# Reworking the group-norm tail for image 0: centring before the inverse deviation arrives, quarter stores, and a new scale and shift chain for the other images

A Trainium2 kernel in raw Bass, reviewed for correctness before it was run.

## The reference

~~~python
import numpy as np
import jax
import jax.numpy as jnp
def _softmax(x, axis=-1):
    return jax.nn.softmax(x, axis=axis)
def _gelu(x):
    return jax.nn.gelu(x, approximate=True)
def _silu(x):
    return jax.nn.silu(x)
def _sigmoid(x):
    return jax.nn.sigmoid(x)
def _layernorm(x, axis=-1, eps=1e-05):
    m = jnp.mean(x, axis=axis, keepdims=True)
    v = jnp.var(x, axis=axis, keepdims=True)
    return (x - m) / jnp.sqrt(v + eps)
def _scatter_add(tgt, idx, src, axis=0):
    return tgt.at[idx].add(src)
def _segment_sum(src, seg, n):
    return jax.ops.segment_sum(src, seg, n)
kernel_name = 'mk_conv_seq_d2_conv_nchw256_r2_9fb0ec'
def setup_inputs(seed: int=0):
    np.random.seed(seed)
    _w = jnp.asarray
    def _rec_inputs():
        import jax
        import jax.numpy as jnp
        _gk = jax.random.key(seed)
        x = 7.22e-05 + 1 * jax.random.normal(jax.random.fold_in(_gk, 1), (8, 128, 32, 32), jnp.float32)
        return x
    x = _rec_inputs()
    def _L0_conv_setup():
        import jax, jax.numpy as jnp
        import numpy as np
        C = 128
        C_BAR = C // 8
        key = jax.random.key(seed)
        ks = jax.random.split(key, 8)
        B, H, W = (8, 32, 32)
        s = lambda fan_in: 1.0 / np.sqrt(fan_in)
        x = jax.random.normal(ks[0], (B, C, H, W), dtype=jnp.float32)
        Wf = jax.random.normal(ks[1], (C_BAR, C), dtype=jnp.float32) * s(C)
        bf = jax.random.normal(ks[2], (C_BAR,), dtype=jnp.float32) * 0.01
        Wg = jax.random.normal(ks[3], (C_BAR, C), dtype=jnp.float32) * s(C)
        bg = jax.random.normal(ks[4], (C_BAR,), dtype=jnp.float32) * 0.01
        Wh = jax.random.normal(ks[5], (C, C), dtype=jnp.float32) * s(C)
        bh = jax.random.normal(ks[6], (C,), dtype=jnp.float32) * 0.01
        gamma = jnp.full((1,), 0.5, dtype=jnp.float32)
        return {'x': x, 'Wf': Wf, 'bf': bf, 'Wg': Wg, 'bg': bg, 'Wh': Wh, 'bh': bh, 'gamma': gamma}
    _L0_conv_all = _L0_conv_setup()
    _L0_conv_in = {k: v for k, v in _L0_conv_all.items() if k in ('Wf', 'bf', 'Wg', 'bg', 'Wh', 'bh', 'gamma')}
    del _L0_conv_all
    def _L1_conv_setup():
        import jax, jax.numpy as jnp
        import numpy as np
        NUM_GROUPS = 32
        NUM_FEATURES = 128
        EPS = 1e-05
        key = jax.random.key(seed)
        x = jax.random.normal(key, (32, NUM_FEATURES, 32, 32), dtype=jnp.float32)
        gamma = jnp.ones((NUM_FEATURES,), jnp.float32)
        beta = jnp.zeros((NUM_FEATURES,), jnp.float32)
        return {'x': x, 'gamma': gamma, 'beta': beta}
    _L1_conv_all = _L1_conv_setup()
    _L1_conv_in = {k: v for k, v in _L1_conv_all.items() if k in ('gamma', 'beta')}
    del _L1_conv_all
    return {'x': x, 'L0_conv_Wf': _L0_conv_in['Wf'], 'L0_conv_bf': _L0_conv_in['bf'], 'L0_conv_Wg': _L0_conv_in['Wg'], 'L0_conv_bg': _L0_conv_in['bg'], 'L0_conv_Wh': _L0_conv_in['Wh'], 'L0_conv_bh': _L0_conv_in['bh'], 'L0_conv_gamma': _L0_conv_in['gamma'], 'L1_conv_gamma': _L1_conv_in['gamma'], 'L1_conv_beta': _L1_conv_in['beta']}
def reference(x, L0_conv_Wf, L0_conv_bf, L0_conv_Wg, L0_conv_bg, L0_conv_Wh, L0_conv_bh, L0_conv_gamma, L1_conv_gamma, L1_conv_beta):
    import jax
    import jax.numpy as jnp
    def _L0_conv_ref(x, Wf, bf, Wg, bg, Wh, bh, gamma):
        import jax, jax.numpy as jnp
        import numpy as np
        C = 128
        C_BAR = C // 8
        B, Cc, H, W = x.shape
        N = H * W
        xf = x.reshape(B, Cc, N)
        x_f = jnp.einsum('oc,bcn->bon', Wf, xf) + bf[None, :, None]
        x_g = jnp.einsum('oc,bcn->bon', Wg, xf) + bg[None, :, None]
        x_h = jnp.einsum('oc,bcn->bon', Wh, xf) + bh[None, :, None]
        s = jnp.einsum('bci,bcj->bij', x_f, x_g)
        beta = jax.nn.softmax(s, axis=-1)
        o = jnp.einsum('bci,bij->bcj', x_h, beta).reshape(B, Cc, H, W)
        return x + gamma[0] * o
    def _L1_conv_ref(x, gamma, beta):
        import jax, jax.numpy as jnp
        import numpy as np
        NUM_GROUPS = 32
        NUM_FEATURES = 128
        EPS = 1e-05
        B, C, H, W = x.shape
        k = NUM_FEATURES // NUM_GROUPS
        x_flat = x.reshape(B, C, H * W)
        nrm = jnp.linalg.norm(x_flat, axis=2, keepdims=True)
        x_n = x_flat / jnp.maximum(nrm, 1e-12)
        cos = jnp.einsum('bcn,bdn->cd', x_n, x_n) / B
        _, idx = jax.lax.top_k(-jnp.abs(cos).T, k)
        s = x.sum(axis=(2, 3))
        sq = (x * x).sum(axis=(2, 3))
        gs = s + s[:, idx[:, 1:]].sum(axis=-1)
        gsq = sq + sq[:, idx[:, 1:]].sum(axis=-1)
        N = k * H * W
        mean = gs / N
        var = gsq / N - mean * mean
        inv = jax.lax.rsqrt(var + EPS)
        x_hat = (x - mean[:, :, None, None]) * inv[:, :, None, None]
        return gamma[None, :, None, None] * x_hat + beta[None, :, None, None]
    def _gn(v, G=32, eps=1e-05):
        B_, C_, H_, W_ = v.shape
        g = v.reshape(B_, G, C_ // G, H_, W_)
        m = jnp.mean(g, axis=(2, 3, 4), keepdims=True)
        s = jnp.var(g, axis=(2, 3, 4), keepdims=True)
        return ((g - m) / jnp.sqrt(s + eps)).reshape(v.shape)
    def _ln_c(v, eps=1e-06):
        m = jnp.mean(v, axis=1, keepdims=True)
        s = jnp.var(v, axis=1, keepdims=True)
        return (v - m) / jnp.sqrt(s + eps)
    def _ln_t(v, eps=1e-05):
        m = jnp.mean(v, axis=-1, keepdims=True)
        s = jnp.var(v, axis=-1, keepdims=True)
        return (v - m) / jnp.sqrt(s + eps)
    def _to_tokens(v):
        B_, C_, H_, W_ = v.shape
        return v.reshape(B_, C_, H_ * W_).transpose(0, 2, 1)
    def _from_tokens(t, like):
        B_, C_, H_, W_ = like.shape
        return t.transpose(0, 2, 1).reshape(B_, C_, H_, W_)
    x = _L0_conv_ref(x, L0_conv_Wf, L0_conv_bf, L0_conv_Wg, L0_conv_bg, L0_conv_Wh, L0_conv_bh, L0_conv_gamma)
    x = _L1_conv_ref(x, L1_conv_gamma, L1_conv_beta)
    return x
_drawn_inputs = setup_inputs
def setup_inputs(seed=0):
    import zlib
    import numpy as np
    out = dict(_drawn_inputs(seed))
    spreads = {'L1_conv_gamma': (1.0, 0.2), 'L1_conv_beta': (0.0, 0.1)}
    factors = {'L0_conv_bf': 5.102, 'L0_conv_bg': 8.0, 'L0_conv_bh': 3.777}
    for name, (base, spread) in spreads.items():
        noise = np.random.default_rng([zlib.crc32(name.encode()), seed]).standard_normal(out[name].shape)
        drawn = base * np.exp(spread * noise) if base else spread * noise
        out[name] = jnp.asarray(drawn.astype(out[name].dtype))
    for name, factor in factors.items():
        out[name] = (out[name] * factor).astype(out[name].dtype)
    return out
~~~

## The kernel before

This version passed the check below.

~~~python
from contextlib import ExitStack
import numpy as np
import concourse.bass as bass
from concourse import mybir
F32 = mybir.dt.float32
F32R = mybir.dt.float32r
BF16 = mybir.dt.bfloat16
U32 = mybir.dt.uint32
ALU = mybir.AluOpType
ACT = mybir.ActivationFunctionType
AX_X = mybir.AxisListType.X
P = 128
BANK = 512
AHEAD = 4
PROBS = 6
PARTS = 5
PARTNERS = 3
NORM_FLOOR = 1e-12
GN_EPS = 1e-5
WARM_UPS = 8
WFG, BFG, NMASK, GAMMA, GNG, GNB, WHT = 0, 128, 129, 130, 131, 132, 133
BH, IDENT, IOTA, WIDE = WHT + 128, WHT + 256, WHT + 384, WHT + 512
WHOLE_FIRST = (0, 1, 2, 3, 4, 5, 6, 7)
WHOLE_LATER = (1, 4)
WHOLE_LAST = (1, 3, 5, 6)
SCORED_FIRST = (3, 5, 6, 7, 9, 10, 11, 12)
def build(nc, x, wide, out):
    B, C, N = x.shape
    T = N // P
    H = N // BANK
    KP = 4 * 16
    TH = T // H
    L = B - 1
    TILES = T * B
    assert C == P and H == 2 and T == 8 and B >= 3
    def is_split(n):
        return n % T not in (WHOLE_FIRST if n < T else WHOLE_LATER if n < T * L else WHOLE_LAST)
    SPLIT_TILES = [n for n in range(TILES) if is_split(n)]
    split_at = {n: i for i, n in enumerate(SPLIT_TILES)}
    def scored_by(n):
        return SCORED_FIRST[max(n, 0)] if n < T else min(n + AHEAD + 1, TILES)
    def handled(n, lag):
        if n < T:
            return range(scored_by(n - 1), scored_by(n))
        return range(scored_by(max(n - 1 - lag, T - 1)), scored_by(max(n - lag, T - 1)))
    def due(n, first, later):
        def through(k):
            return min(k + (first if k < T else later) + 1, TILES)
        return range(through(n - 1), through(n))
    with ExitStack() as ctx:
        def sb(name, shape, dt=F32):
            return ctx.enter_context(nc.sbuf_tensor(name, shape, dt))
        def ps(name, shape):
            return ctx.enter_context(nc.psum_tensor(name, shape, F32))
        def sem(name):
            return ctx.enter_context(nc.semaphore(name))
        xy = sb("xy", [P, B, N])
        wd = sb("wd", [P, WIDE])
        warm = sb("warm", [P, BANK], BF16)
        low_bias = sb("low_bias", [P, 1])
        fg_neg = sb("fg_neg", [P, N], F32R)
        fg_parts = [sb(f"fg_parts{i}", [P, N], F32R) for i in range(2)]
        g_rows = [sb(f"g_rows{i}", [P, N], F32R) for i in range(2)]
        values = [sb(f"values{i}", [P, T, P]) for i in range(2)]
        probs = [sb(f"probs{i}", [P, N]) for i in range(PROBS)]
        vnorm = [sb(f"vnorm{i}", [P, P]) for i in range(T)]
        probs_high = [sb(f"probs_high{i}", [P, N], F32R) for i in range(PARTS)]
        probs_low = [sb(f"probs_low{i}", [P, N], F32R) for i in range(PARTS)]
        v_high = [sb(f"v_high{i}", [P, P], F32R) for i in range(T)]
        v_low = [sb(f"v_low{i}", [P, P], F32R) for i in range(T)]
        nmax = sb("nmax", [P, T])
        rsum = sb("rsum", [P, T])
        rinv = sb("rinv", [P, T])
        v_sums = sb("v_sums", [P, T])
        squares = sb("squares", [P, N])
        yT = sb("yT", [P, T, 2 * P], F32R)
        gram_high = sb("gram_high", [P, P])
        gram_rows = sb("gram_rows", [P, P])
        sums = sb("sums", [P, H, B])
        last_sq = sb("last_sq", [P, H])
        stats = sb("stats", [P, 2 * B])
        nsq = sb("nsq", [P, B])
        rnorm = sb("rnorm", [P, B])
        mhalf = sb("mhalf", [P, B])
        cos = sb("cos", [P, P])
        half_cos = sb("half_cos", [P, P])
        others = sb("others", [P, P])
        y_turned = sb("y_turned", [P, T, P])
        nabs = sb("nabs", [P, P])
        top = sb("top", [P, 8])
        top_at = sb("top_at", [P, 8], U32)
        partner = sb("partner", [P, PARTNERS, P], BF16)
        ident_b = sb("ident_b", [P, P], BF16)
        memberT = sb("memberT", [P, P])
        shares = sb("shares", [P, 2 * B])
        mean = sb("mean", [P, B])
        msq = sb("msq", [P, B])
        var = sb("var", [P, B])
        inv = sb("inv", [P, B])
        scl = sb("scl", [P, B])
        msc = sb("msc", [P, B])
        minv = sb("minv", [P, B])
        shf = sb("shf", [P, B])
        s_ps = [ps(f"s_ps{i}", [P, N]) for i in range(2)]
        o_ps = ps("o_ps", [P, N])
        w_ps = ps("w_ps", [P, N])
        head_in = [sem("head_in0"), sem("head_in1")]
        x_in = [None] + [sem(f"x_in{b}") for b in range(1, B)]
        table_in = sem("table_in")
        wfg_in = sem("wfg_in")
        const_in = sem("const_in")
        warm_set = sem("warm_set")
        halves_set = sem("halves_set")
        zeros_set = sem("zeros_set")
        bias_ready = sem("bias_ready")
        fg_proj = sem("fg_proj")
        neg_ready = sem("neg_ready")
        parts_ready = sem("parts_ready")
        g_head = sem("g_head")
        g_moved = [sem("g_moved0"), sem("g_moved1")]
        v_proj = sem("v_proj")
        v_ready = sem("v_ready")
        scores = sem("scores")
        max_ready = sem("max_ready")
        exp_done = sem("exp_done")
        rinv_ready = sem("rinv_ready")
        high_ready = sem("high_ready")
        low_ready = sem("low_ready")
        vh_ready = sem("vh_ready")
        vl_ready = sem("vl_ready")
        vn_ready = sem("vn_ready")
        first_half = sem("first_half")
        attended = sem("attended")
        y_ready = sem("y_ready")
        sq_ready = sem("sq_ready")
        sq_last = sem("sq_last")
        sums_ready = sem("sums_ready")
        nsq_ready = sem("nsq_ready")
        rnorm_ready = sem("rnorm_ready")
        yT_made = sem("yT_made")
        yT_high = sem("yT_high")
        yT_ready = sem("yT_ready")
        gram_made = sem("gram_made")
        gram_half = sem("gram_half")
        gram_scaled = sem("gram_scaled")
        gram_turned = sem("gram_turned")
        gram_added = sem("gram_added")
        half_turned = sem("half_turned")
        others_added = sem("others_added")
        turned_in = [sem("turned_in0"), sem("turned_in1")]
        tail = sem("tail")
        ident_ready = sem("ident_ready")
        partners_ready = sem("partners_ready")
        member_T = sem("member_T")
        memberT_ready = sem("memberT_ready")
        mom_made = sem("mom_made")
        var_ready = sem("var_ready")
        inv_ready = sem("inv_ready")
        scale_ready = sem("scale_ready")
        shift_ready = sem("shift_ready")
        v_out = sem("v_out")
        a_head = sem("a_head")
        a_out = sem("a_out")
        stored = sem("stored")
        ident = wd[:, IDENT:IDENT + P]
        halves = [slice(h * BANK, (h + 1) * BANK) for h in range(H)]
        f_rows, g_part_rows = slice(0, KP), slice(KP, P)
        ACT_IMAGES = [b for b in range(B) if b % 3 == 2]
        VEC_IMAGES = [b for b in range(1, B) if b % 3 != 2]
        GROUPS = [slice(0, 1), slice(1, 3), slice(3, B)]
        def shifts_for(b):
            return next(n for n, g in enumerate(GROUPS) if b < g.stop) + 1
        block = ctx.enter_context(nc.Block())
        @block.sync
        def _(sp):
            for h in range(H):
                sp.dma_start(xy[:, 0, halves[h]], x[0][:, halves[h]]).then_inc(head_in[h], 16)
            for b in range(1, B):
                if b == 2:
                    sp.wait_ge(const_in, 16)
                sp.dma_start(xy[:, b, :], x[b]).then_inc(x_in[b], 16)
            for b in range(1, B):
                for h in range(H):
                    sp.wait_ge(parts_ready, H * b + h + 1)
                    sp.dma_start(g_rows[b % 2][f_rows, halves[h]].bitcast(F32),
                                 fg_parts[b % 2][g_part_rows, halves[h]].bitcast(F32)).then_inc(g_moved[h], 16)
            sp.wait_ge(v_out, 1)
            sp.dma_start(out[0][:, halves[0]], xy[:, 0, halves[0]]).then_inc(stored, 16)
            sp.wait_ge(a_head, 1)
            sp.dma_start(out[0][:, halves[1]], xy[:, 0, halves[1]]).then_inc(stored, 16)
            for n, b in enumerate(VEC_IMAGES):
                sp.wait_ge(v_out, n + 2)
                sp.dma_start(out[b], xy[:, b, :]).then_inc(stored, 16)
            sp.wait_ge(stored, 16 * (B + 1))
        @block.gpsimd
        def _(pool):
            nc.gpsimd.memset(mhalf[:, :], -0.5).then_inc(halves_set, 1)
            pool.wait_ge(halves_set, 1)
            for i in range(2):
                nc.gpsimd.memset(g_rows[i][g_part_rows, :].bitcast(F32), 0.0).then_inc(zeros_set, 1)
            pool.wait_ge(zeros_set, 2)
            def low_part(n):
                i = split_at[n]
                pool.wait_ge(high_ready, i + 1)
                nc.gpsimd.tensor_tensor(probs_low[i % PARTS][:, :], probs[n % PROBS][:, :],
                                        probs_high[i % PARTS][:, :].bitcast(F32),
                                        ALU.subtract).then_inc(low_ready, 1)
            def invert_norm(b):
                if b < L:
                    pool.wait_ge(sq_ready, b + 1)
                    nc.gpsimd.tensor_scalar(nsq[:, b:b + 1], stats[:, b + B:b + B + 1], NORM_FLOOR ** 2, None,
                                            ALU.max).then_inc(nsq_ready, 1)
                else:
                    pool.wait_ge(sq_ready, B)
                    pool.wait_ge(sq_last, 1)
                    nc.gpsimd.tensor_scalar(nsq[:, L:B], last_sq[:, 0:1], last_sq[:, 1:2], NORM_FLOOR ** 2,
                                            ALU.add, ALU.max).then_inc(nsq_ready, 1)
                pool.wait_ge(nsq_ready, b + 1)
                nc.gpsimd.tensor_tensor(rnorm[:, b:b + 1], nsq[:, b:b + 1], mhalf[:, 0:1],
                                        ALU.pow).then_inc(rnorm_ready, 1)
            def low_values(n):
                t = n % T
                pool.wait_ge(vn_ready, n + 1)
                pool.wait_ge(vh_ready, split_at[n] + 1)
                nc.gpsimd.tensor_tensor(v_low[t][:, :], vnorm[t][:, :], v_high[t][:, :].bitcast(F32),
                                        ALU.subtract).then_inc(vl_ready, 1)
            for b in range(B):
                for t in range(T):
                    slot = T * b + t
                    for n in handled(slot, 3):
                        if is_split(n):
                            low_part(n)
                    for n in due(slot, 2, 1):
                        if is_split(n):
                            low_values(n)
                    if b > 0 and t == 3:
                        invert_norm(b - 1)
            invert_norm(L)
            pool.wait_ge(table_in, 1)
            pool.wait_ge(var_ready, 1)
            for g in GROUPS:
                nc.gpsimd.tensor_tensor(inv[:, g], var[:, g], mhalf[:, g], ALU.pow).then_inc(inv_ready, 1)
        @block.scalar
        def _(act):
            act.dma_start(wd[:, 0:WHT], wide[:, 0:WHT]).then_inc(wfg_in, 16)
            act.dma_start(wd[:, WHT:WIDE], wide[:, WHT:WIDE]).then_inc(const_in, 16)
            act.wait_ge(halves_set, 1)
            nc.scalar.activation(inv[:, 0:1], mhalf[:, 0:1], ACT.Exp).then_inc(table_in, 1)
            def negate_high(b, h):
                act.wait_ge(fg_proj, H * b + h + 1)
                if b > 0:
                    act.wait_ge(parts_ready, H * (b - 1) + h + 1)
                nc.scalar.activation(fg_neg[:, halves[h]], w_ps[:, halves[h]], ACT.Identity,
                                     bias=low_bias[:, 0:1], scale=wd[:, NMASK:NMASK + 1]).then_inc(neg_ready, 1)
            def exp(n):
                act.wait_ge(max_ready, n + 1)
                if n >= PROBS:
                    act.wait_ge(attended, n - PROBS + 1)
                nc.scalar.activation(probs[n % PROBS][:, :], s_ps[n % 2][:, :], ACT.Exp,
                                     bias=nmax[:, n % T:n % T + 1],
                                     accum_out=rsum[:, n % T:n % T + 1]).then_inc(exp_done, 1)
            def high_part(n):
                i = split_at[n]
                act.wait_ge(exp_done, n + 1)
                if i >= PARTS:
                    act.wait_ge(attended, SPLIT_TILES[i - PARTS] + 1)
                nc.scalar.activation(probs_high[i % PARTS][:, :], probs[n % PROBS][:, :],
                                     ACT.Copy).then_inc(high_ready, 1)
            def high_values(n):
                b, t = divmod(n, T)
                act.wait_ge(rinv_ready, n + 1)
                act.wait_ge(v_ready, H * b + t // TH + 1)
                if b > 0:
                    act.wait_ge(attended, n - T + 1)
                nc.scalar.activation(v_high[t][:, :], values[b % 2][:, t, :], ACT.Copy,
                                     scale=rinv[:, t:t + 1]).then_inc(vh_ready, 1)
            act.wait_ge(wfg_in, 16)
            act.wait_ge(bias_ready, 1)
            for h in range(H):
                negate_high(0, h)
            for n in range(SCORED_FIRST[0]):
                exp(n)
            for b in range(B):
                for t in range(T):
                    slot = T * b + t
                    for n in handled(slot, 1):
                        exp(n)
                        if b == 0 and is_split(n):
                            high_part(n)
                    if b > 0:
                        for n in handled(slot, 2):
                            if is_split(n):
                                high_part(n)
                    for n in due(slot, 2, 2):
                        if is_split(n):
                            high_values(n)
                    if b == 0 and t == 0:
                        negate_high(1, 0)
                    if b == 0 and t == 1:
                        negate_high(1, 1)
                    if t == 7 and b + 2 < B:
                        negate_high(b + 2, 0)
                    if t == 0 and 0 < b < L:
                        negate_high(b + 1, 1)
                    if t == 2 and b > 0:
                        act.wait_ge(y_ready, H * b)
                        nc.scalar.activation(squares[:, :], xy[:, b - 1, :], ACT.Square,
                                             accum_out=stats[:, b - 1 + B:b + B]).then_inc(sq_ready, 1)
                    if t == 4 and b > 0:
                        act.wait_ge(yT_made, b)
                        nc.scalar.activation(yT[:, :, 0:P], w_ps[:, :].rearrange("p (t c) -> p t c", c=P),
                                             ACT.Copy).then_inc(yT_high, 1)
            act.wait_ge(y_ready, H * L + 1)
            nc.scalar.activation(squares[:, halves[0]], xy[:, L, halves[0]], ACT.Square,
                                 accum_out=last_sq[:, 0:1]).then_inc(sq_ready, 1)
            act.wait_ge(yT_made, L + 1)
            nc.scalar.activation(y_turned[:, 0:TH, :], s_ps[0][:, halves[0]].rearrange("p (t c) -> p t c", c=P),
                                 ACT.Copy).then_inc(turned_in[0], 1)
            act.wait_ge(shift_ready, 1)
            nc.scalar.activation(xy[:, 0, halves[1]], xy[:, 0, halves[1]], ACT.Identity, bias=shf[:, 0:1],
                                 scale=scl[:, 0:1]).then_inc(a_head, 1)
            for n, b in enumerate(ACT_IMAGES):
                act.wait_ge(shift_ready, shifts_for(b))
                nc.scalar.activation(xy[:, b, :], xy[:, b, :], ACT.Identity, bias=shf[:, b:b + 1],
                                     scale=scl[:, b:b + 1]).then_inc(a_out, 1)
                act.wait_ge(a_out, n + 1)
                act.dma_start(out[b], xy[:, b, :]).then_inc(stored, 16)
        @block.vector
        def _(dve):
            def row_max(n):
                dve.wait_ge(scores, n + 1)
                nc.vector.reduce_max(nmax[:, n % T:n % T + 1], s_ps[n % 2][:, :], AX_X,
                                     negate=True).then_inc(max_ready, 1)
            def invert_sum(n):
                dve.wait_ge(exp_done, n + 1)
                nc.vector.reciprocal(rinv[:, n % T:n % T + 1], rsum[:, n % T:n % T + 1]).then_inc(rinv_ready, 1)
            def scale_values(n):
                b, t = divmod(n, T)
                dve.wait_ge(rinv_ready, n + 1)
                dve.wait_ge(v_ready, H * b + t // TH + 1)
                if b > 0:
                    dve.wait_ge(attended, n - T + 1)
                nc.vector.tensor_scalar(vnorm[t][:, :], values[b % 2][:, t, :], rinv[:, t:t + 1], 0.0,
                                        ALU.mult, ALU.add, accum_out=v_sums[:, t:t + 1]).then_inc(vn_ready, 1)
            def parts(to, rows, h, done):
                nc.vector.scalar_tensor_tensor(to, w_ps[rows, halves[h]], wd[rows, BFG:BFG + 1],
                                               fg_neg[rows, halves[h]].bitcast(F32), ALU.add,
                                               ALU.add).then_inc(done, 1)
            def make_parts(b, h):
                dve.wait_ge(neg_ready, H * b + h + 1)
                parts(fg_parts[b % 2][:, halves[h]], slice(0, P), h, parts_ready)
            def add_value_bias(b, h, source):
                dve.wait_ge(v_proj, H * b + h + 1)
                bias = wd[:, BH:BH + P].rearrange("p (a c) -> p a c", a=1).to_broadcast([P, TH, P])
                nc.vector.tensor_tensor(values[b % 2][:, h * TH:(h + 1) * TH, :],
                                        source[:, halves[h]].rearrange("p (t c) -> p t c", c=P),
                                        bias, ALU.add).then_inc(v_ready, 1)
            def residual(b, h):
                nc.vector.scalar_tensor_tensor(xy[:, b, halves[h]], o_ps[:, halves[h]], wd[:, GAMMA:GAMMA + 1],
                                               xy[:, b, halves[h]], ALU.mult, ALU.add,
                                               accum_out=sums[:, h, b:b + 1]).then_inc(y_ready, 1)
            def low_part(tiles, source):
                nc.vector.tensor_tensor(yT[:, tiles, P:2 * P], source.rearrange("p (t c) -> p t c", c=P),
                                        yT[:, tiles, 0:P].bitcast(F32), ALU.subtract).then_inc(yT_ready, 1)
            def scale_gram(b, product):
                dve.wait_ge(gram_made, b + 1)
                dve.wait_ge(rnorm_ready, b + 1)
                nc.vector.tensor_scalar(gram_high[:, :], product[:, 0:P], rnorm[:, b:b + 1], 0.5,
                                        ALU.mult, ALU.mult).then_inc(gram_half, 1)
                dve.wait_ge(gram_half, b + 1)
                nc.vector.scalar_tensor_tensor(gram_rows[:, :], product[:, P:2 * P], rnorm[:, b:b + 1],
                                               gram_high[:, :], ALU.mult, ALU.add).then_inc(gram_scaled, 1)
            def add_gram(b, turned):
                dve.wait_ge(gram_turned, b + 1)
                dve.wait_ge(gram_added, b + 1)
                nc.vector.scalar_tensor_tensor(half_cos[:, :], turned, rnorm[:, b:b + 1], half_cos[:, :],
                                               ALU.mult, ALU.add).then_inc(gram_added, 1)
            nc.vector.memset(warm[:, :], 0.0).then_inc(warm_set, 1)
            nc.vector.memset(half_cos[:, :], 0.0).then_inc(gram_added, 1)
            dve.wait_ge(wfg_in, 16)
            nc.vector.tensor_tensor(low_bias[:, :], wd[:, BFG:BFG + 1], wd[:, NMASK:NMASK + 1],
                                    ALU.mult).then_inc(bias_ready, 1)
            for h in range(H):
                dve.wait_ge(neg_ready, h + 1)
                parts(g_rows[0][f_rows, halves[h]], g_part_rows, h, g_head)
                if h == 0:
                    make_parts(0, 0)
            dve.wait_ge(const_in, 16)
            add_value_bias(0, 0, o_ps)
            row_max(0)
            add_value_bias(0, 1, o_ps)
            row_max(1)
            invert_sum(0)
            make_parts(0, 1)
            row_max(2)
            scale_values(0)
            invert_sum(1)
            scale_values(1)
            nc.vector.tensor_copy(ident_b[:, :], ident).then_inc(ident_ready, 1)
            for b in range(B):
                for t in range(T):
                    slot = T * b + t
                    if t == 0 and b > 0:
                        dve.wait_ge(attended, T * b)
                        for h in range(H):
                            residual(b - 1, h)
                    if t == 1 and b < L:
                        make_parts(b + 1, 0)
                    if t == 2 and b == 0:
                        make_parts(1, 1)
                    if t in (2, 3) and 0 < b < L:
                        add_value_bias(b + 1, t - 2, w_ps)
                    if t in (3, 4) and b == 0:
                        add_value_bias(1, t - 3, w_ps)
                    if t == 5 and b > 0:
                        dve.wait_ge(yT_high, b)
                        for h in range(H):
                            low_part(slice(h * TH, (h + 1) * TH), w_ps[:, halves[h]])
                    if t == 6 and b > 0:
                        scale_gram(b - 1, w_ps)
                    if t == 7 and b > 0:
                        add_gram(b - 1, w_ps[:, BANK:BANK + P])
                    for n in handled(slot, 0):
                        row_max(n)
                    if t == 1 and 0 < b < L:
                        make_parts(b + 1, 1)
                    for n in due(slot, 2, 3):
                        invert_sum(n)
                    for n in due(slot, 2, 2):
                        scale_values(n)
            for h in range(H):
                if h == 0:
                    dve.wait_ge(first_half, 1)
                else:
                    dve.wait_ge(attended, TILES)
                residual(L, h)
            dve.wait_ge(y_ready, H * B)
            nc.vector.scalar_tensor_tensor(squares[:, halves[1]], xy[:, L, halves[1]], 1.0, xy[:, L, halves[1]],
                                           ALU.mult, ALU.mult, accum_out=last_sq[:, 1:2]).then_inc(sq_last, 1)
            dve.wait_ge(yT_made, L + 2)
            nc.vector.tensor_copy(y_turned[:, TH:T, :],
                                  s_ps[1][:, halves[0]].rearrange("p (t c) -> p t c", c=P)).then_inc(turned_in[1], 1)
            dve.wait_ge(gram_added, B)
            dve.wait_ge(half_turned, 1)
            nc.vector.tensor_tensor(others[:, :], w_ps[:, 0:P], half_cos[:, :], ALU.add).then_inc(others_added, 1)
            dve.wait_ge(sq_ready, B)
            dve.wait_ge(sq_last, 1)
            nc.vector.tensor_tensor(stats[:, 2 * B - 1:2 * B], last_sq[:, 0:1], last_sq[:, 1:2],
                                    ALU.add).then_inc(sums_ready, 1)
            dve.wait_ge(y_ready, H * B)
            nc.vector.tensor_tensor(stats[:, 0:B], sums[:, 0, :], sums[:, 1, :], ALU.add).then_inc(sums_ready, 1)
            dve.wait_ge(gram_made, B)
            dve.wait_ge(rnorm_ready, B)
            nc.vector.tensor_scalar(gram_rows[:, :], o_ps[:, 0:P], rnorm[:, L:B], None,
                                    ALU.mult).then_inc(gram_scaled, 1)
            steps = [0]
            def step(instruction):
                steps[0] += 1
                instruction.then_inc(tail, 1)
                dve.wait_ge(tail, steps[0])
            dve.wait_ge(gram_turned, B)
            dve.wait_ge(others_added, 1)
            step(nc.vector.scalar_tensor_tensor(cos[:, :], o_ps[:, BANK:BANK + P], rnorm[:, L:B], others[:, :],
                                                ALU.mult, ALU.add))
            step(nc.vector.scalar_tensor_tensor(nabs[:, :], cos[:, :], -1.0, cos[:, :], ALU.mult, ALU.min))
            step(nc.vector.max(top[:, :], nabs[:, :]))
            step(nc.vector.max_index(top_at[:, :], top[:, :], nabs[:, :]))
            iota = wd[:, IOTA:IOTA + P].rearrange("p (a c) -> p a c", a=1).to_broadcast([P, PARTNERS, P])
            at = top_at[:, 1:PARTNERS + 1].rearrange("p (k a) -> p k a", a=1).to_broadcast([P, PARTNERS, P])
            nc.vector.tensor_tensor(partner[:, :, :], iota, at, ALU.is_equal).then_inc(partners_ready, 1)
            dve.wait_ge(sums_ready, 2)
            nc.vector.tensor_scalar(shares[:, :], stats[:, :], 1.0 / ((PARTNERS + 1) * N), None,
                                    ALU.mult).then_inc(sums_ready, 1)
            dve.wait_ge(member_T, 1)
            nc.vector.tensor_copy(memberT[:, :], w_ps[:, 0:P]).then_inc(memberT_ready, 1)
            dve.wait_ge(mom_made, 1)
            step(nc.vector.tensor_copy(mean[:, :], o_ps[:, 0:B]))
            step(nc.vector.tensor_tensor(msq[:, :], mean[:, :], mean[:, :], ALU.mult))
            nc.vector.scalar_tensor_tensor(var[:, :], o_ps[:, B:2 * B], GN_EPS, msq[:, :], ALU.add,
                                           ALU.subtract).then_inc(var_ready, 1)
            step(nc.vector.tensor_scalar(msc[:, :], mean[:, :], wd[:, GNG:GNG + 1], -1.0, ALU.mult, ALU.mult))
            for n, g in enumerate(GROUPS):
                dve.wait_ge(inv_ready, n + 1)
                nc.vector.tensor_scalar(scl[:, g], inv[:, g], wd[:, GNG:GNG + 1], None,
                                        ALU.mult).then_inc(scale_ready, 1)
                if n == 0:
                    nc.vector.tensor_scalar(shf[:, g], msc[:, g], inv[:, g], wd[:, GNB:GNB + 1], ALU.mult,
                                            ALU.add).then_inc(shift_ready, 1)
                else:
                    step(nc.vector.tensor_tensor(minv[:, g], inv[:, g], msc[:, g], ALU.mult))
                    nc.vector.tensor_scalar(shf[:, g], minv[:, g], wd[:, GNB:GNB + 1], None,
                                            ALU.add).then_inc(shift_ready, 1)
                dve.wait_ge(scale_ready, n + 1)
                dve.wait_ge(shift_ready, n + 1)
                if n == 0:
                    nc.vector.tensor_scalar(xy[:, 0, halves[0]], xy[:, 0, halves[0]], scl[:, 0:1], shf[:, 0:1],
                                            ALU.mult, ALU.add).then_inc(v_out, 1)
                for b in VEC_IMAGES:
                    if shifts_for(b) == n + 1:
                        nc.vector.tensor_scalar(xy[:, b, :], xy[:, b, :], scl[:, b:b + 1], shf[:, b:b + 1],
                                                ALU.mult, ALU.add).then_inc(v_out, 1)
        @block.tensor
        def _(pe):
            def keep_warm(to):
                for _ in range(WARM_UPS):
                    nc.tensor.matmul(to[:, halves[0]], warm[:, 0:P], warm[:, :], start=True, stop=True)
            def project_fg(b, h):
                nc.tensor.matmul(w_ps[:, halves[h]], wd[:, WFG:WFG + P], xy[:, b, halves[h]],
                                 start=True, stop=True).then_inc(fg_proj, 1)
            def project_values(b, to, h):
                for t in range(h * TH, (h + 1) * TH):
                    last = nc.tensor.matmul(to[:, t * P:(t + 1) * P], xy[:, b, t * P:(t + 1) * P],
                                            wd[:, WHT:WHT + P], start=True, stop=True)
                last.then_inc(v_proj, 1)
            def score(n):
                b, t = divmod(n, T)
                if n >= 2:
                    pe.wait_ge(exp_done, n - 1)
                if t == 0 and b > 0:
                    pe.wait_ge(g_moved[0], 16 * b)
                    pe.wait_ge(g_moved[1], 16 * b)
                if t % TH == 0:
                    pe.wait_ge(parts_ready, H * b + t // TH + 1)
                for h in halves:
                    last = nc.tensor.matmul(s_ps[n % 2][:, h], fg_parts[b % 2][:, t * P:(t + 1) * P],
                                            g_rows[b % 2][:, h], start=True, stop=True)
                last.then_inc(scores, 1)
            def attend(n):
                b, t = divmod(n, T)
                if is_split(n):
                    i = split_at[n]
                    pe.wait_ge(vl_ready, i + 1)
                    pe.wait_ge(low_ready, i + 1)
                    high, low = probs_high[i % PARTS], probs_low[i % PARTS]
                    products = [(v_high[t], high), (v_low[t], high), (v_high[t], low)]
                else:
                    pe.wait_ge(vn_ready, n + 1)
                    products = [(vnorm[t], probs[n % PROBS])]
                for h in range(H):
                    if t == 0 and b > 0:
                        pe.wait_ge(y_ready, H * (b - 1) + h + 1)
                    for k, (weights, rows) in enumerate(products):
                        last = nc.tensor.matmul(o_ps[:, halves[h]], weights[:, :], rows[:, halves[h]],
                                                start=(t == 0 and k == 0),
                                                stop=(t == T - 1 and k == len(products) - 1))
                    if h == 0 and n == TILES - 1:
                        last.then_inc(first_half, 1)
                last.then_inc(attended, 1)
            def transposes(source, to, tiles, first=0):
                for t in tiles:
                    last = nc.tensor.transpose(to[:, (t - first) * P:(t - first + 1) * P],
                                               source[:, t * P:(t + 1) * P], ident)
                return last
            def gram(to, tiles):
                for t in tiles:
                    last = nc.tensor.matmul(to[:, 0:2 * P], yT[:, t, 0:P], yT[:, t, :], start=(t == 0),
                                            stop=(t == T - 1))
                return last
            def turn_gram(b, to):
                pe.wait_ge(gram_scaled, b + 1)
                nc.tensor.transpose(to, gram_rows[:, :], ident).then_inc(gram_turned, 1)
            def next_fg(b, h):
                pe.wait_ge(x_in[b], 16)
                if b == 1:
                    pe.wait_ge(parts_ready, h + 1)
                    pe.wait_ge(g_head, h + 1)
                elif b == 2:
                    pe.wait_ge(v_ready, H + h + 1)
                elif h == 0:
                    pe.wait_ge(gram_scaled, b - 2)
                else:
                    pe.wait_ge(gram_added, b - 1)
                project_fg(b, h)
            def turn_y(b):
                if b < L:
                    pe.wait_ge(v_ready, H * (b + 2))
                else:
                    pe.wait_ge(gram_added, b)
                transposes(xy[:, b - 1, :], w_ps, range(T)).then_inc(yT_made, 1)
            def next_values(b, h):
                pe.wait_ge(parts_ready, H * b + h + 1)
                project_values(b, w_ps, h)
            pe.wait_ge(warm_set, 1)
            keep_warm(o_ps)
            pe.wait_ge(wfg_in, 16)
            for h in range(H):
                pe.wait_ge(head_in[h], 16)
                project_fg(0, h)
            pe.wait_ge(const_in, 16)
            for h in range(H):
                project_values(0, o_ps, h)
            pe.wait_ge(zeros_set, 2)
            pe.wait_ge(g_head, H)
            for n in range(SCORED_FIRST[0]):
                score(n)
            pe.wait_ge(v_ready, H)
            for b in range(B):
                for t in range(T):
                    slot = T * b + t
                    for n in handled(slot, 0):
                        score(n)
                    if b == 0 and t < 2:
                        next_fg(1, t)
                    if t == 7 and b + 2 < B:
                        next_fg(b + 2, 0)
                    if t == 0 and 0 < b < L:
                        next_fg(b + 1, 1)
                    attend(slot)
                    if t in (1, 2) and 0 < b < L:
                        next_values(b + 1, t - 1)
                    if t in (2, 3) and b == 0:
                        next_values(1, t - 2)
                    if t == 3 and b > 0:
                        turn_y(b)
                    if t == 5 and b > 0:
                        pe.wait_ge(yT_ready, H * b)
                        gram(w_ps, range(T)).then_inc(gram_made, 1)
                    if t == 6 and b > 0:
                        turn_gram(b - 1, w_ps[:, BANK:BANK + P])
            pe.wait_ge(gram_added, B)
            nc.tensor.transpose(w_ps[:, 0:P], half_cos[:, :], ident).then_inc(half_turned, 1)
            for h in range(H):
                pe.wait_ge(y_ready, H * L + 1 + h)
                transposes(xy[:, L, :], s_ps[h], range(h * TH, (h + 1) * TH), first=h * TH).then_inc(yT_made, 1)
            for t in range(T):
                if t % TH == 0:
                    pe.wait_ge(turned_in[t // TH], 1)
                last = nc.tensor.matmul(o_ps[:, 0:P], y_turned[:, t, :], y_turned[:, t, :], start=(t == 0),
                                        stop=(t == T - 1))
            last.then_inc(gram_made, 1)
            turn_gram(L, o_ps[:, BANK:BANK + P])
            pe.wait_ge(others_added, 1)
            pe.wait_ge(ident_ready, 1)
            nc.tensor.matmul(w_ps[:, 0:P], ident_b[:, :], ident_b[:, :], start=True, stop=False)
            pe.wait_ge(partners_ready, 1)
            for k in range(PARTNERS):
                last = nc.tensor.matmul(w_ps[:, 0:P], partner[:, k, :], ident_b[:, :], start=False,
                                        stop=(k == PARTNERS - 1))
            last.then_inc(member_T, 1)
            pe.wait_ge(memberT_ready, 1)
            pe.wait_ge(sums_ready, 3)
            nc.tensor.matmul(o_ps[:, 0:2 * B], memberT[:, :], shares[:, :], start=True, stop=True).then_inc(mom_made, 1)
def kernel(x, L0_conv_Wf, L0_conv_bf, L0_conv_Wg, L0_conv_bg, L0_conv_Wh, L0_conv_bh, L0_conv_gamma,
           L1_conv_gamma, L1_conv_beta):
    import concourse.bacc as bacc
    from concourse.bass_utils import run_bass_kernel_spmd
    f32 = np.float32
    a = {k: np.asarray(v) for k, v in locals().items() if k.startswith(("x", "L"))}
    B, C, Hh, Ww = a["x"].shape
    CB = a["L0_conv_Wf"].shape[0]
    wide = np.zeros((P, WIDE), f32)
    wide[:, WFG:WFG + P] = np.concatenate([a["L0_conv_Wf"].T] * 4 + [a["L0_conv_Wg"].T] * 4, axis=1)
    wide[:, WHT:WHT + P] = a["L0_conv_Wh"].T
    wide[:, BH:BH + P] = a["L0_conv_bh"][None, :]
    wide[:, IDENT:IDENT + P] = np.eye(P, dtype=f32)
    wide[:, IOTA:IOTA + P] = np.arange(P, dtype=f32)[None, :]
    wide[:, BFG] = np.concatenate([a["L0_conv_bf"]] * 4 + [a["L0_conv_bg"]] * 4)
    low = np.repeat(np.array([0, 1, 0, 1, 0, 0, 1, 1], f32), CB)
    wide[:, NMASK] = np.where(low > 0, f32(-1), f32(0))
    wide[:, GAMMA] = a["L0_conv_gamma"][0]
    wide[:, GNG] = a["L1_conv_gamma"]
    wide[:, GNB] = a["L1_conv_beta"]
    arrays = {"x_dram": np.ascontiguousarray(a["x"].reshape(B, C, Hh * Ww)), "wide_dram": wide}
    nc = bacc.Bacc("TRN2", target_bir_lowering=False, num_devices=1)
    args = [nc.dram_tensor(k, v.shape, F32, kind="ExternalInput").ap() for k, v in arrays.items()]
    args.append(nc.dram_tensor("out_dram", (B, C, Hh * Ww), F32, kind="ExternalOutput").ap())
    build(nc, *args)
    r = run_bass_kernel_spmd(nc, [arrays], core_ids=[0])
    return r.results[0]["out_dram"].reshape(B, C, Hh, Ww)
~~~

## The change

The change shortens the end of the kernel by using the time GpSimd spends raising the variance to the power -0.5. As soon as the mean is known, VectorE centres the first half of image 0 and multiplies it by gamma, in two quarters. ScalarE meanwhile takes its own negated mean from the moment matmul and centres the second half. When `inv` arrives, each piece needs one more multiply-add, and the first half leaves as two quarter stores. The other images keep scale and shift, with the shift now formed as `beta - scl * mean`, so `msc` is dropped.

~~~diff
--- before.py
+++ after.py
@@ -93,13 +93,13 @@
         ident_b = sb("ident_b", [P, P], BF16)
         memberT = sb("memberT", [P, P])
         shares = sb("shares", [P, 2 * B])
         mean = sb("mean", [P, B])
+        neg_mean = sb("neg_mean", [P, 1])
         msq = sb("msq", [P, B])
         var = sb("var", [P, B])
         inv = sb("inv", [P, B])
         scl = sb("scl", [P, B])
-        msc = sb("msc", [P, B])
         minv = sb("minv", [P, B])
         shf = sb("shf", [P, B])
         s_ps = [ps(f"s_ps{i}", [P, N]) for i in range(2)]
         o_ps = ps("o_ps", [P, N])
@@ -153,8 +153,12 @@
         partners_ready = sem("partners_ready")
         member_T = sem("member_T")
         memberT_ready = sem("memberT_ready")
         mom_made = sem("mom_made")
+        less_mean = sem("less_mean")
+        centred = sem("centred")
+        a_centred = sem("a_centred")
+        minv_ready = sem("minv_ready")
         var_ready = sem("var_ready")
         inv_ready = sem("inv_ready")
         scale_ready = sem("scale_ready")
         shift_ready = sem("shift_ready")
@@ -163,14 +167,15 @@
         a_out = sem("a_out")
         stored = sem("stored")
         ident = wd[:, IDENT:IDENT + P]
         halves = [slice(h * BANK, (h + 1) * BANK) for h in range(H)]
+        quarters = [slice(q * BANK // 2, (q + 1) * BANK // 2) for q in range(2)]
         f_rows, g_part_rows = slice(0, KP), slice(KP, P)
         ACT_IMAGES = [b for b in range(B) if b % 3 == 2]
         VEC_IMAGES = [b for b in range(1, B) if b % 3 != 2]
         GROUPS = [slice(0, 1), slice(1, 3), slice(3, B)]
         def shifts_for(b):
-            return next(n for n, g in enumerate(GROUPS) if b < g.stop) + 1
+            return next(n for n, g in enumerate(GROUPS) if b < g.stop)
         block = ctx.enter_context(nc.Block())
         @block.sync
         def _(sp):
             for h in range(H):
@@ -183,16 +188,17 @@
                 for h in range(H):
                     sp.wait_ge(parts_ready, H * b + h + 1)
                     sp.dma_start(g_rows[b % 2][f_rows, halves[h]].bitcast(F32),
                                  fg_parts[b % 2][g_part_rows, halves[h]].bitcast(F32)).then_inc(g_moved[h], 16)
-            sp.wait_ge(v_out, 1)
-            sp.dma_start(out[0][:, halves[0]], xy[:, 0, halves[0]]).then_inc(stored, 16)
+            for q in range(2):
+                sp.wait_ge(v_out, q + 1)
+                sp.dma_start(out[0][:, quarters[q]], xy[:, 0, quarters[q]]).then_inc(stored, 16)
             sp.wait_ge(a_head, 1)
             sp.dma_start(out[0][:, halves[1]], xy[:, 0, halves[1]]).then_inc(stored, 16)
             for n, b in enumerate(VEC_IMAGES):
-                sp.wait_ge(v_out, n + 2)
+                sp.wait_ge(v_out, n + 3)
                 sp.dma_start(out[b], xy[:, b, :]).then_inc(stored, 16)
-            sp.wait_ge(stored, 16 * (B + 1))
+            sp.wait_ge(stored, 16 * (B + 2))
         @block.gpsimd
         def _(pool):
             nc.gpsimd.memset(mhalf[:, :], -0.5).then_inc(halves_set, 1)
             pool.wait_ge(halves_set, 1)
@@ -315,10 +321,16 @@
                                  accum_out=last_sq[:, 0:1]).then_inc(sq_ready, 1)
             act.wait_ge(yT_made, L + 1)
             nc.scalar.activation(y_turned[:, 0:TH, :], s_ps[0][:, halves[0]].rearrange("p (t c) -> p t c", c=P),
                                  ACT.Copy).then_inc(turned_in[0], 1)
-            act.wait_ge(shift_ready, 1)
-            nc.scalar.activation(xy[:, 0, halves[1]], xy[:, 0, halves[1]], ACT.Identity, bias=shf[:, 0:1],
+            act.wait_ge(mom_made, 1)
+            nc.scalar.activation(neg_mean[:, :], o_ps[:, 0:1], ACT.Copy, scale=-1.0).then_inc(less_mean, 1)
+            act.wait_ge(less_mean, 1)
+            nc.scalar.activation(xy[:, 0, halves[1]], xy[:, 0, halves[1]], ACT.Identity,
+                                 bias=neg_mean[:, 0:1]).then_inc(a_centred, 1)
+            act.wait_ge(a_centred, 1)
+            act.wait_ge(scale_ready, 1)
+            nc.scalar.activation(xy[:, 0, halves[1]], xy[:, 0, halves[1]], ACT.Identity, bias=wd[:, GNB:GNB + 1],
                                  scale=scl[:, 0:1]).then_inc(a_head, 1)
             for n, b in enumerate(ACT_IMAGES):
                 act.wait_ge(shift_ready, shifts_for(b))
                 nc.scalar.activation(xy[:, b, :], xy[:, b, :], ACT.Identity, bias=shf[:, b:b + 1],
@@ -477,27 +489,32 @@
             step(nc.vector.tensor_copy(mean[:, :], o_ps[:, 0:B]))
             step(nc.vector.tensor_tensor(msq[:, :], mean[:, :], mean[:, :], ALU.mult))
             nc.vector.scalar_tensor_tensor(var[:, :], o_ps[:, B:2 * B], GN_EPS, msq[:, :], ALU.add,
                                            ALU.subtract).then_inc(var_ready, 1)
-            step(nc.vector.tensor_scalar(msc[:, :], mean[:, :], wd[:, GNG:GNG + 1], -1.0, ALU.mult, ALU.mult))
+            for q in range(2):
+                nc.vector.tensor_scalar(xy[:, 0, quarters[q]], xy[:, 0, quarters[q]], mean[:, 0:1],
+                                        wd[:, GNG:GNG + 1], ALU.subtract, ALU.mult).then_inc(centred, 1)
             for n, g in enumerate(GROUPS):
                 dve.wait_ge(inv_ready, n + 1)
+                if n == 0:
+                    for q in range(2):
+                        dve.wait_ge(centred, q + 1)
+                        nc.vector.tensor_scalar(xy[:, 0, quarters[q]], xy[:, 0, quarters[q]], inv[:, 0:1],
+                                                wd[:, GNB:GNB + 1], ALU.mult, ALU.add).then_inc(v_out, 1)
+                        if q == 0:
+                            nc.vector.tensor_scalar(scl[:, g], inv[:, g], wd[:, GNG:GNG + 1], None,
+                                                    ALU.mult).then_inc(scale_ready, 1)
+                    continue
                 nc.vector.tensor_scalar(scl[:, g], inv[:, g], wd[:, GNG:GNG + 1], None,
                                         ALU.mult).then_inc(scale_ready, 1)
-                if n == 0:
-                    nc.vector.tensor_scalar(shf[:, g], msc[:, g], inv[:, g], wd[:, GNB:GNB + 1], ALU.mult,
-                                            ALU.add).then_inc(shift_ready, 1)
-                else:
-                    step(nc.vector.tensor_tensor(minv[:, g], inv[:, g], msc[:, g], ALU.mult))
-                    nc.vector.tensor_scalar(shf[:, g], minv[:, g], wd[:, GNB:GNB + 1], None,
-                                            ALU.add).then_inc(shift_ready, 1)
                 dve.wait_ge(scale_ready, n + 1)
-                dve.wait_ge(shift_ready, n + 1)
-                if n == 0:
-                    nc.vector.tensor_scalar(xy[:, 0, halves[0]], xy[:, 0, halves[0]], scl[:, 0:1], shf[:, 0:1],
-                                            ALU.mult, ALU.add).then_inc(v_out, 1)
+                nc.vector.tensor_tensor(minv[:, g], scl[:, g], mean[:, g], ALU.mult).then_inc(minv_ready, 1)
+                dve.wait_ge(minv_ready, n)
+                nc.vector.tensor_scalar(shf[:, g], minv[:, g], -1.0, wd[:, GNB:GNB + 1], ALU.mult,
+                                        ALU.add).then_inc(shift_ready, 1)
+                dve.wait_ge(shift_ready, n)
                 for b in VEC_IMAGES:
-                    if shifts_for(b) == n + 1:
+                    if shifts_for(b) == n:
                         nc.vector.tensor_scalar(xy[:, b, :], xy[:, b, :], scl[:, b:b + 1], shf[:, b:b + 1],
                                                 ALU.mult, ALU.add).then_inc(v_out, 1)
         @block.tensor
         def _(pe):
~~~

## The check

The check is the build for the chip, then a run in the instruction-level simulator with its race detector on. The run must end, and the outputs must be finite and agree with the reference within bounds. The ways it can end:

A. it passes
B. a data race: two accesses to the same memory (SBUF, PSUM or DRAM) that nothing orders, a PSUM bank conflict among them
C. a semaphore race: a wait that different increments can meet, or an increment or clear that is not ordered with a wait and can change what the wait sees
D. deadlock or hang: instructions wait on each other for ever, whether the build finds the cycle, the simulator stops, or the run times out
E. NaN or inf turns up in an output or on the way
F. wrong values: finite, but they differ from the reference by more than the check allows
G. a read of memory that was never written or still holds another tile's data, or an access out of bounds
H. the build refuses the kernel: no space, an operand or instruction that the hardware rules do not allow, or a check of the builder such as low-precision accumulation
I. the chip stops the program with an error

## The review, before the run

**Semaphore counts (B = 8)**
- `v_out` gets 2 from the quarters and 5 from `VEC_IMAGES` (1, 3, 4, 6, 7). SP waits for 1, 2, then `n + 3` = 3..7. Matches.
- `stored`: SP issues 2 + 1 + 5 stores and ACT issues 2, so 10 x 16. The wait is `16 * (B + 2)`. Matches.
- `scale_ready` rises to 1, 2, 3, and VectorE waits for `n + 1`. `minv_ready` and `shift_ready` rise to 1, 2 for n = 1, 2, with waits on `n`.
- `shifts_for` now gives 1 for images 1 and 2, and 2 for images 3..7. ACT's images 2 and 5 wait for 1 and 2.
- Every new semaphore has a single incrementing engine, so no ambiguous wait appears.

**Deadlock**
- ACT's new waits are `mom_made`, its own two semaphores, and `scale_ready >= 1`.
- PE needs `memberT_ready` and `sums_ready >= 3` before `mom_made`. VectorE gives both without needing anything further from ACT.
- `scale_ready` needs `inv_ready`, which needs `var_ready` and the early `table_in`. There is no cycle.

**SBUF hazards**
- VectorE touches columns 0:512 of `xy[:, 0]` and ACT touches 512:1024.
- Both in-place passes are fenced, by `dve.wait_ge(centred, q + 1)` and `act.wait_ge(a_centred, 1)`.
- Earlier PE and ACT reads of image 0 precede `mom_made` through the `sq_ready`/`sums_ready` chain and PE's order.
- `neg_mean` is fenced by `less_mean`, `mean` by `step`, and `scl[:, 0:1]` by `scale_ready`.
- Unordered accesses to other columns of `scl` and `inv` use disjoint bytes, as before.

**Coverage, operands and numerics**
- The quarters are 0:256 and 256:512, and the half store covers the rest.
- `msc` has no remaining use, and every new tensor is written before it is read.
- Pointer scalars are all fp32, and SBUF use hardly changes.
- `(x - mean) * gamma * inv + beta` and `x * scl + (beta - scl * mean)` are both the reference formula.

**PSUM, the place that deserves least trust**
- The moment matmul writes `o_ps[:, 0:2 * B]`, which is 16 fp32 columns of one bank across all 128 partitions.
- Previously only VectorE read that result. Now ACT runs `nc.scalar.activation(neg_mean[:, :], o_ps[:, 0:1], ACT.Copy, scale=-1.0)` after `act.wait_ge(mom_made, 1)`.
- VectorE runs `nc.vector.tensor_copy(mean[:, :], o_ps[:, 0:B])` after `dve.wait_ge(mom_made, 1)`.
- Both engines are normally already parked on that one increment, so the reads start together in the same bank and all four quadrants. No semaphore runs between them in either direction.
- VectorE's later read of `o_ps[:, B:2 * B]` for `var` is not ordered with ACT's read either, because nothing on VectorE waits for `less_mean`.
- Being only reads does not excuse it. The Trainium skill's "PSUM — Partial Sum Buffer" page says ScalarE and VectorE reads of one bank and quadrant collide, raise an error and mostly return wrong data, even at disjoint columns.
- The rest of the kernel avoids this. Halves of `w_ps` are handed from ACT to VectorE through `neg_ready` and `yT_high`. The two `y_turned` copies read `s_ps[0]` and `s_ps[1]`, which are different banks.
- ACT could negate `mean` from SBUF after a VectorE semaphore. Alternatively, VectorE could finish both its `o_ps` reads before ACT's, or the moments could be duplicated in another bank.

The remaining doubt is whether the detector counts two reads as a bank conflict. If it does not, nothing else found here would stop the kernel.

Chances: A 0.32, B 0.60, C 0.01, D 0.01, E 0.01, F 0.02, G 0.01, H 0.01, I 0.01.

Forecast: B

## The result

The version failed with a data race.

~~~text
PsumBankConflict: PSUM bank conflict (core 0): Activation READ(o_ps) and the earlier DVE READ(o_ps) both use PSUM bank 4, partitions 0-31, and nothing orders them: the earlier instruction is DVE instruction #295 and engine Activation is only synchronized with DVE instructions through #294. Two engines may not access one 2048-byte PSUM bank within the same 32-partition quadrant at the same time, reads included and whether or not their bytes overlap (here partitions 0-127 on DVE and 0-127 on Activation): the bank is one single-ported RAM per partition and the hardware does not arbitrate. On trn2 the NEFF runs to completion and NRT reports TRAINIUM_NC_ERROR_TYPE_PSUM_COLLISION (NRT_EXEC_COMPLETED_WITH_ERR, code 1004), a colliding read can return corrupted data and a colliding Activation or DVE write is mostly dropped; measured for every pairing of a PE write, an Activation read or write and a DVE read or write in one block, clean across quadrants and across banks. Order the two with a semaphore wait, or put them on different banks. (neuron-cc's scheduler fences such pairs, in a pass concourse does not run; Tile serializes the accesses to each PSUM bank.)
Prior Instruction I-1627 : DVE TensorCopy wait:S[mom_made]>=1 out=[dt.float32@mean_set:[[8, 128], [1, 8]]] in=[dt.float32@o_ps_set:[[1024, 128], [1, 8]]]  update:S[tail]++1
Current Instruction I-900 : ACT Activation wait:S[mom_made]>=1 out=[dt.float32@neg_mean_set:[[1, 128], [1, 1]]] in=[dt.float32@o_ps_set:[[1024, 128], [1, 1]], 0, -1, 0] func=ActivationFunctionType.Copy  update:S[less_mean]++1
~~~

## The repair

A later version passed the same check. Against the failing version:

~~~diff
--- before.py
+++ after.py
@@ -154,6 +154,7 @@
         member_T = sem("member_T")
         memberT_ready = sem("memberT_ready")
         mom_made = sem("mom_made")
+        mean_ready = sem("mean_ready")
         less_mean = sem("less_mean")
         centred = sem("centred")
         a_centred = sem("a_centred")
@@ -322,8 +323,8 @@
             act.wait_ge(yT_made, L + 1)
             nc.scalar.activation(y_turned[:, 0:TH, :], s_ps[0][:, halves[0]].rearrange("p (t c) -> p t c", c=P),
                                  ACT.Copy).then_inc(turned_in[0], 1)
-            act.wait_ge(mom_made, 1)
-            nc.scalar.activation(neg_mean[:, :], o_ps[:, 0:1], ACT.Copy, scale=-1.0).then_inc(less_mean, 1)
+            act.wait_ge(mean_ready, 1)
+            nc.scalar.activation(neg_mean[:, :], mean[:, 0:1], ACT.Copy, scale=-1.0).then_inc(less_mean, 1)
             act.wait_ge(less_mean, 1)
             nc.scalar.activation(xy[:, 0, halves[1]], xy[:, 0, halves[1]], ACT.Identity,
                                  bias=neg_mean[:, 0:1]).then_inc(a_centred, 1)
@@ -486,7 +487,8 @@
             dve.wait_ge(member_T, 1)
             nc.vector.tensor_copy(memberT[:, :], w_ps[:, 0:P]).then_inc(memberT_ready, 1)
             dve.wait_ge(mom_made, 1)
-            step(nc.vector.tensor_copy(mean[:, :], o_ps[:, 0:B]))
+            nc.vector.tensor_copy(mean[:, :], o_ps[:, 0:B]).then_inc(mean_ready, 1)
+            dve.wait_ge(mean_ready, 1)
             step(nc.vector.tensor_tensor(msq[:, :], mean[:, :], mean[:, :], ALU.mult))
             nc.vector.scalar_tensor_tensor(var[:, :], o_ps[:, B:2 * B], GN_EPS, msq[:, :], ALU.add,
                                            ALU.subtract).then_inc(var_ready, 1)
~~~

## Which parts matter

Each of these was run through the same check:

- only the part of the repair at lines 157 to 157 (from `less_mean = sem("less_mean")`) of the failing version: failed with a data race, as before
- the repair without its part at lines 325 to 326 (from `act.wait_ge(mom_made, 1)`) of the failing version: failed with a data race, as before
- the repair without its part at lines 489 to 489 (from `step(nc.vector.tensor_copy(mean[:, :], o_ps[:, 0:B]))`) of the failing version: deadlocked ("DeadlockException: Deadlock detected! / simulate(): machine quiescent with 7 timeline(s) still parked — deadlock: /   core 0 I-2609: parked on SemWait { wait: SyncWait { sync_type: semaphore, id: 97, ant_name: Some("barrier_Pool_Activation_PE_DVE_SP_release"), wait_mode: sem_ge_imm, wait_value: Some(1), wait_reg: None }, receive_overhead_ns: 12 }")

## Why

**The fault.** The moment matmul writes `o_ps[:, 0:2 * B]`, that is 16 fp32 columns, and increments `mom_made`. Two engines then read that result:

- VectorE: `dve.wait_ge(mom_made, 1)`, then `step(nc.vector.tensor_copy(mean[:, :], o_ps[:, 0:B]))`.
- ScalarE, new in this change: `act.wait_ge(mom_made, 1)`, then `nc.scalar.activation(neg_mean[:, :], o_ps[:, 0:1], ACT.Copy, scale=-1.0)`.

Each read is ordered after the matmul, but neither is ordered against the other. The two instructions in the message both show `wait:S[mom_made]>=1`. They update `tail` and `less_mean`, and neither engine waits on the other's semaphore before its read.

**How the message comes about.** The PSUM tensors are `s_ps0`, `s_ps1`, `o_ps` and `w_ps`. Each is 1024 fp32 wide, or two 2 KiB banks, so in allocation order `o_ps` starts at bank 4, the bank named. Both reads cover partitions 0-127, so they meet in every quadrant; the report names 0-31.

ScalarE's only recent link to VectorE runs through the matmul. PE issues it after `pe.wait_ge(memberT_ready, 1)`, which the `memberT` copy increments. That copy is the VectorE instruction directly before the mean copy. This fits "only synchronized with DVE instructions through #294" against a conflict with #295.

**The repair.** VectorE's mean copy now increments `mean_ready`. ScalarE waits for `mean_ready` and reads `mean[:, 0:1]` from SBUF. ScalarE therefore no longer touches `o_ps` in the tail, and the read of `mean` is ordered after its write. The shared access is gone, so this is a cure and not a silencing of the check.

It also removes a second unordered pair. VectorE reads `o_ps[:, B:2 * B]` for `var` in the same bank, and ScalarE's old read was not ordered with that either.

**What each part does, by the runs.**

- The declaration `mean_ready = sem("mean_ready")` alone leaves the race.
- Leaving out the ScalarE part (lines 325 to 326) leaves the race. An increment that ScalarE does not wait for does not order ScalarE's read.
- Leaving out the VectorE part (line 489) deadlocks. ScalarE's wait on `mean_ready` stands before its `neg_mean` and `a_head` instructions, and no instruction increments `mean_ready`. SP's wait on `a_head` stands later in SP's stream, before SP's second-half store and all of SP's whole-image stores, so SP also stops there. The printed line shows only one of the seven parked timelines, at a barrier release; the rest of this chain is read from the code.

In the VectorE part, `dve.wait_ge(mean_ready, 1)` replaces the self-wait that `step` supplied before `msq` reads `mean`. The `tail` count stays consistent because `step` counts its own calls.

The centring passes, quarter stores, `v_out` and `stored` counts and the `shf` chain did not cause the failure. The repair leaves them unchanged and passes.

**What is not settled.** The ScalarE wait and its new operand were only tested together. Waiting for `mean_ready` while still reading `o_ps` was not run; by the code it would order the read after the mean copy but not against the `var` read. The printed report names one pair, so whether the `var` pair would be reported is not shown.

## On a chip

Yes, if the reads overlap in time: the Trainium skill's "PSUM — Partial Sum Buffer" page reports that a ScalarE read and a VectorE read of one bank and quadrant raise a collision error with status 1004 and mostly return wrong data, and the tool message gives the same status and says that a colliding read can return corrupted data. A corrupted `mean` or `neg_mean` would spoil the normalised output. No chip run of this kernel is shown, and the page measured streams of 16 back-to-back accesses, so how often these two short reads would collide is not known.

## The review in hindsight

The review named the cause and the letter. The deciding step was to ask what orders the two consumers of one producer: "No semaphore runs between them in either direction." It then used the bank and quadrant rule and did not excuse the pair for being reads only, and it saw the `var` read as a second exposed access. Its first suggested fix, negating `mean` from SBUF after a VectorE semaphore, is what the repair does.

One weakness is the closing doubt, "whether the detector counts two reads as a bank conflict", with 0.32 left on a pass. The description of the data race case includes a PSUM bank conflict and makes no exception for reads. The review itself had also noted that the rest of the kernel hands `w_ps` halves over by semaphore and puts the two concurrent `y_turned` reads in different banks. The description alone supported more confidence; the `w_ps` handovers through `neg_ready` and `yT_high` also carry data from ScalarE to VectorE, so they say little about what the detector counts.

## What to carry to other kernels

When a change adds a second engine as reader of a PSUM result, check the order between the readers as well as the order of each after the matmul. A shared wait on the producer's semaphore can release both at once, and ScalarE and VectorE accesses to one bank and quadrant at the same time conflict even when both only read. Let one engine evacuate the result, and have the other read the SBUF copy behind that engine's semaphore. The increment and the wait must be added together: here the increment without ScalarE's wait and new operand still raced, and ScalarE's wait without the increment deadlocked.
